# A change to a kernel

A Trainium2 kernel in raw Bass. Each change is traced through the code before it is run; then its result is given, and at the end why.

## The inputs

From the reference program:

~~~python
kernel_name = 'mk_conv_attn_hybrid_d4_conv_nchw512_r4_16571d'
~~~

The reference program's inputs, by name, type and shape:

~~~text
x: float32 [16, 128, 16, 16]
L0_conv_memory: float32 [256, 128]
L1_conv_w1: float32 [384, 128]
L1_conv_b1: float32 [384]
L1_conv_wa: float32 [128, 128]
L1_conv_ba: float32 [128]
L1_conv_wb: float32 [384, 128]
L1_conv_bb: float32 [384]
L1_conv_w2: float32 [128, 128]
L1_conv_b2: float32 [128]
L2_attn_wq: float32 [128, 128]
L2_attn_wk: float32 [128, 128]
L2_attn_wv: float32 [128, 128]
L2_attn_wo: float32 [128, 16]
L2_ffn_gate_w: float32 [16, 128]
L2_ffn_wg: float32 [16, 512, 128]
L2_ffn_wu: float32 [16, 512, 128]
L2_ffn_wd: float32 [16, 128, 512]
L2_ffn_swg: float32 [256, 128]
L2_ffn_swu: float32 [256, 128]
L2_ffn_swd: float32 [128, 256]
L3_attn_w_qkv: float32 [384, 128]
L3_attn_w_out: float32 [128, 128]
L3_ffn_W_router: float32 [128, 8]
L3_ffn_W1: float32 [8, 128, 512]
L3_ffn_b1: float32 [8, 512]
L3_ffn_W2: float32 [8, 512, 128]
L3_ffn_b2: float32 [8, 128]
~~~

## The kernel

This version passes the check below. Parts that the changes do not touch are left out, as marked.

~~~python
from contextlib import ExitStack
import concourse.bass as bass
from concourse import mybir
import numpy as np
F32 = mybir.dt.float32
BF16 = mybir.dt.bfloat16
I32 = mybir.dt.int32
U32 = mybir.dt.uint32
ALU = mybir.AluOpType
ACT = mybir.ActivationFunctionType
AX = mybir.AxisListType
P = 128
C = 128
B, HH, WW = 16, 16, 16
T = HH * WW
NT = B * T // P
MEM = 256
NH, HD = 8, 16
TOPK = 2
SLOTS = 80 * P
ROW = C + 1
# ... lines 22 to 27 left out
    def sb(self, name, shape, dt=F32):
        return self.ctx.enter_context(self.nc.sbuf_tensor(name, shape, dt))
    def ps(self, name, shape, dt=F32):
        return self.ctx.enter_context(self.nc.psum_tensor(name, shape, dt))
    def sem(self, name):
        self.sems.append(self.nc.alloc_semaphore(name))
        return self.sems[-1]
# ... lines 35 to 63 left out
def prepare_and_first_norm(nc, top, x, memory, keep):
    with ExitStack() as ctx:
# ... lines 66 to 78 left out
        block = ctx.enter_context(nc.Block())
        @block.sync
        def _(sp):
            sp.dma_start(mem_rows[:], memory.rearrange("(m p) c -> p m c", p=P)).then_inc(mem_in, 16)
            for i in range(4):
                sp.dma_start(keep.xc[:, 4 * i:4 * i + 4, :],
                             x[4 * i:4 * i + 4].rearrange("b c h w -> c b (h w)")).then_inc(x_in[i], 16)
        @block.gpsimd
        def _(pool):
            pool.memset(keep.ident[:], 0.0).then_inc(const_ready, 1)
            pool.memset(keep.group4[:], 0.25).then_inc(const_ready, 1)
            pool.memset(keep.ones[:], 1.0).then_inc(const_ready, 1)
            pool.wait_ge(const_ready, 3)
            pool.affine_select(out=keep.ident[:], in_=keep.ident[:], compare_op=ALU.not_equal, fill=1.0,
                               base=0, pattern=[[-1, P]], channel_multiplier=1).then_inc(const_ready, 1)
            v = keep.group4[:].rearrange("p (g k) -> p g k", k=4)
            pool.affine_select(out=v, in_=v, compare_op=ALU.is_ge, fill=0.0,
                               base=0, pattern=[[-4, 32], [0, 4]], channel_multiplier=1).then_inc(const_ready, 1)
            pool.wait_ge(const_ready, 5)
            pool.affine_select(out=v, in_=v, compare_op=ALU.is_ge, fill=0.0,
                               base=3, pattern=[[4, 32], [0, 4]], channel_multiplier=-1).then_inc(const_ready, 1)
        @block.scalar
        def _(act):
            act.wait_ge(mem_len, 2)
            act.activation(mem_norm[:, 2:4], mem_norm[:, 0:2], ACT.Sqrt).then_inc(mem_len, 1)
            norm_scalar(act, g)
# ... lines 105 to 127 left out
        def _(pe):
            pe.wait_ge(const_ready, 6)
            pe.wait_ge(mem_step, 2)
            for m in range(2):
                last = pe.transpose(ps_mem[:, m * P:(m + 1) * P], mem_rows[:, m, :], keep.ident[:])
            last.then_inc(mem_turned, 1)
            norm_tensor(pe, g, keep)
# ... lines 135 to 145 left out
        self.summed = s.sem(name + "_summed")
        self.step = s.sem(name + "_step")
        self.rstd = s.sem(name + "_rstd")
def norm_vector(dve, g, keep, eps=1e-5):
    for b in range(B):
        dve.bn_aggr(g.mv[:, b, :], keep.bn[:, b, :]).then_inc(g.aggregated, 1)
    dve.wait_ge(g.aggregated, B)
    mean, var = g.mv[:, :, 0], g.mv[:, :, 1]
    dve.tensor_tensor(g.sq[:], mean, mean, ALU.mult).then_inc(g.channel, 1)
    dve.tensor_copy(g.both[:, 0, :], mean).then_inc(g.channel, 1)
    dve.wait_ge(g.channel, 2)
    dve.tensor_tensor(g.both[:, 1, :], var, g.sq[:], ALU.add).then_inc(g.channel, 1)
    dve.wait_ge(g.summed, 1)
    dve.tensor_copy(g.group[:].rearrange("p a b -> p (a b)"), g.ps[:, 0:2 * B]).then_inc(g.step, 1)
    dve.wait_ge(g.step, 1)
    dve.tensor_tensor(g.sq[:], g.group[:, 0, :], g.group[:, 0, :], ALU.mult).then_inc(g.step, 1)
    dve.wait_ge(g.step, 2)
    dve.scalar_tensor_tensor(g.gvar[:], g.group[:, 1, :], eps, g.sq[:], ALU.add, ALU.subtract).then_inc(g.step, 1)
    dve.wait_ge(g.rstd, 1)
    dve.reciprocal(keep.rstd[:], g.gstd[:]).then_inc(g.step, 1)
    dve.wait_ge(g.step, 4)
    dve.scalar_tensor_tensor(keep.shift[:], g.group[:, 0, :], -1.0, keep.rstd[:], ALU.mult, ALU.mult).then_inc(g.step, 1)
def norm_scalar(act, g):
    act.wait_ge(g.step, 3)
    act.activation(g.gstd[:], g.gvar[:], ACT.Sqrt).then_inc(g.rstd, 1)
def norm_tensor(pe, g, keep):
# ... lines 172 to 178 stand in the diff
        sq = s.sb("sq", [P, 2, 2, P])
        length = s.sb("length", [P, 2, 2])
        best = s.sb("best", [P, 2, 2, 8])
        where = s.sb("where", [P, 2, 2, 8], U32)
        least = s.sb("least", [P, 2, 2])
        hit = s.sb("hit", [P, 2, 2])
        row = s.sb("row", [P, 2, 2, C])
        rowm = s.sb("rowm", [P, 2, 2, C])
# ... lines 187 to 193 stand in the diff
        normed = s.sem("l0_normed")
        squared = s.sem("l0_squared")
        similar = s.sem("l0_similar")
        len_ready = s.sem("l0_len_ready")
        peaked = s.sem("l0_peaked")
        indexed = s.sem("l0_indexed")
        least_ready = s.sem("l0_least_ready")
        hit_ready = s.sem("l0_hit_ready")
        gathered = [s.sem(f"l0_gathered{u}") for u in range(4)]
        masked = s.sem("l0_masked")
        turned = s.sem("l0_turned")
        added = s.sem("l0_added")
        bn_done = s.sem("l0_bn_done")
        block = ctx.enter_context(nc.Block())
        @block.scalar
        def _(act):
            def norm(b, u, early):
                if not early:
                    act.wait_ge(similar, b - 1)
                act.activation(xn[:, u].rearrange("p a b -> p (a b)"), keep.xc[:, b, :], ACT.Identity,
                               bias=keep.shift[:, bass.ds(b, 1)], scale=keep.rstd[:, bass.ds(b, 1)]).then_inc(normed, 1)
            def square(b, u, early):
                act.wait_ge(normed, b + 1)
                if not early:
                    act.wait_ge(similar, b - 1)
                act.activation(sq[:, u], xn[:, u], ACT.Square).then_inc(squared, 1)
# ... lines 220 to 229 left out
                pe.wait_ge(squared, b + 1)
                if not early:
                    pe.wait_ge(indexed, 2 * (b - 1))
                    pe.wait_ge(len_ready, b - 1)
                for h in range(2):
                    pe.matmul(ps_sim[u][:, h, :], xn[:, u, h, :], keep.mem_t[:], start=True, stop=True)
                for h in range(2):
                    last = pe.matmul(ps_len[u][:, h:h + 1], sq[:, u, h, :], keep.ones[:, 0:1], start=True, stop=True)
                last.then_inc(similar, 1)
            def turn(b, u, early):
                pe.wait_ge(masked, 2 * b + 2)
                if not early:
                    pe.wait_ge(added, b - 1)
                for h in range(2):
                    last = pe.transpose(ps_row[u][:, h * P:(h + 1) * P], rowm[:, u, h, :], keep.ident[:])
                last.then_inc(turned, 1)
            lagged(pe, B, 2, [(7, turn), (2, compare)])
            norm_tensor(pe, g, keep)
        @block.gpsimd
        def _(pool):
            def gather(b, u, early):
                pool.wait_ge(indexed, 2 * b + 2)
                if not early:
                    pool.wait_ge(masked, 2 * (b - 1))
                pool.sem_inc(keep.waited)
# ... lines 255 to 274 stand in the diff
                dve.wait_ge(similar, b + 1)
                if not early:
                    dve.wait_ge(hit_ready, b - 1)
                dve.sem_inc(keep.waited)
                for h in range(2):
                    dve.max(best[:, u, h, :], ps_sim[u][:, h, :]).then_inc(peaked, 1)
            def index(b, u, early):
                dve.wait_ge(peaked, 2 * b + 2)
                if not early:
                    dve.wait_ge(gathered[2 * u], 8 * (b - u))
                    dve.wait_ge(gathered[2 * u + 1], 8 * (b - u))
                dve.sem_inc(keep.waited)
                for h in range(2):
                    dve.max_index(where[:, u, h, :], best[:, u, h, :], ps_sim[u][:, h, :]).then_inc(indexed, 1)
            def threshold(b, u, early):
                dve.wait_ge(len_ready, b + 1)
                if not early:
                    dve.wait_ge(hit_ready, b - 1)
                dve.tensor_scalar(least[:, u, :], length[:, u, :], 1e-12, 0.8, ALU.max, ALU.mult).then_inc(least_ready, 1)
            def decide(b, u, early):
                dve.wait_ge(peaked, 2 * b + 2)
                dve.wait_ge(least_ready, b + 1)
                if not early:
                    dve.wait_ge(masked, 2 * (b - 1))
                dve.tensor_tensor(hit[:, u, :], best[:, u, :, 0], least[:, u, :], ALU.is_gt).then_inc(hit_ready, 1)
            def mask(b, u, early):
# ... lines 301 to 325 left out
def gates(nc, top, w1_rows, w1_t, b1, wa_t, ba, wb_t, bb, w2_t, b2, keep):
    with ExitStack() as ctx:
# ... lines 328 to 352 left out
        zeroed = s.sem("l1_zeroed")
# ... lines 354 to 364 left out
        block = ctx.enter_context(nc.Block())
# ... lines 366 to 368 left out
        def _(sp):
            for dst, src in ((w1t[:], w1_t), (wat[:], wa_t), (wbt[:], wb_t), (keep.w2t[:], w2_t),
                             (b1s[:], b1), (bas[:], ba),
                             (bbs[:], bb), (b2s[:], b2)):
                sp.dma_start(dst, src).then_inc(w_in, 16)
            sp.wait_ge(zeroed, 1)
            for k in range(2):
                for q in range(4):
                    sp.dma_start(keep.w1s[Q * q:Q * q + Q, BRANCH_SHIFT[k][q], :],
                                 w1_rows[k * C + Q * q:k * C + Q * q + Q, :]).then_inc(rows_in, 16)
            sp.dma_start(keep.w1s[:, STAY, :], w1_rows[2 * C:3 * C, :]).then_inc(rows_in, 16)
            sp.wait_ge(rows_in, 16 * 9)
        @block.gpsimd
        def _(pool):
            pool.memset(keep.w1s[:], 0.0).then_inc(zeroed, 1)
        @block.scalar
        def _(act):
            with act.Fori(0, B) as b:
                act.activation(pad[:, b, 1:17, 1:17], keep.xc[:, b, :].rearrange("p (h w) -> p h w", w=WW),
                               ACT.Identity, bias=keep.shift2[:, bass.ds(b, 1)],
                               scale=keep.rstd2[:, bass.ds(b, 1)]).then_inc(padded, 1)
            act.wait_ge(hid_ps, 1)
            act.activation(hidden[:], ps_hid[:, 0:B], ACT.Gelu, bias=bas[:, 0:1]).then_inc(hid_sb, 1)
            act.wait_ge(soft, 6)
            act.activation(gate[:], hat[:], ACT.Exp).then_inc(exped, 1)
        @block.vector
        def _(dve):
# ... lines 396 to 432 left out
            dve.wait_ge(soft, 10)
            for half, (a, b) in enumerate(((0, 1), (1, 0))):
                rows = slice(64 * half, 64 * half + 64)
                dve.tensor_copy(keep.gate[rows, 0, :], gate[rows, a, :]).then_inc(soft, 1)
                dve.tensor_copy(keep.gate[rows, 1, :], gate[rows, b, :]).then_inc(soft, 1)
            dve.tensor_copy(keep.gate[:, 2, :], gate[:, 2, :]).then_inc(soft, 1)
            dve.tensor_scalar(mixed[:], gate[:, 0, :], b1s[:, 0:1], None, ALU.mult).then_inc(soft, 1)
            for k in (1, 2):
                dve.wait_ge(soft, 15 + k)
                dve.scalar_tensor_tensor(mixed[:], gate[:, k, :], b1s[:, k:k + 1], mixed[:], ALU.mult, ALU.add).then_inc(soft, 1)
            dve.wait_ge(bias_ps, 1)
            dve.tensor_scalar(keep.zbias[:], ps_bias[:, 0:B], b2s[:, 0:1], None, ALU.add).then_inc(soft, 1)
        @block.tensor
        def _(pe):
            pe.wait_ge(w_in, 16 * 8)
            pe.wait_ge(summed, 11)
            for q in range(4):
                for k in range(3):
                    last = pe.matmul(ps_pool[Q * q:Q * q + Q, 0:B], w1t[:, k * C + Q * q:k * C + Q * q + Q],
                                     sums[:, BRANCH_SHIFT[k][q], :], start=(k == 0), stop=(k == 2))
            last.then_inc(pool_ps, 1)
            pe.wait_ge(pool_sb, 3)
            pe.matmul(ps_hid[:, 0:B], wat[:], pooled[:], start=True, stop=True).then_inc(hid_ps, 1)
            pe.wait_ge(hid_sb, 1)
            for k in range(3):
                last = pe.matmul(ps_hat[:, k * B:(k + 1) * B], wbt[:, k * C:(k + 1) * C], hidden[:], start=True, stop=True)
# ... lines 459 to 465 stand in the diff
        both = s.sb("both", [P, 2, 5, C])
        xnew = s.sb("xnew", [P, 2, 2, P])
        ps_both = [s.ps(f"ps_both{i}", [P, 2, 512]) for i in range(2)]
        ps_z = [s.ps(f"ps_z{i}", [P, 512]) for i in range(2)]
        ps_t = [s.ps(f"ps_t{i}", [P, 512]) for i in range(2)]
        gated = s.sem("cv_gated")
        joined = s.sem("cv_joined")
        copied = s.sem("cv_copied")
        shifted = s.sem("cv_shifted")
# ... lines 475 to 482 stand in the diff
                if not early:
                    dve.wait_ge(joined, b - 1)
                for k in range(3):
                    dve.tensor_scalar(w2g[:, u, k, :], keep.w2t[:], keep.gate[:, k, bass.ds(b, 1)], None,
                                      ALU.mult).then_inc(gated, 1)
            def add(b, u, early):
                dve.wait_ge(shifted, b + 1)
                if not early:
                    dve.wait_ge(turned, b - 1)
                dve.scalar_tensor_tensor(xnew[:, u].rearrange("p a b -> p (a b)"), ps_z[u][:, 0:T],
                                         keep.zbias[:, bass.ds(b, 1)], keep.xc[:, b, :], ALU.add, ALU.add).then_inc(added, 1)
            def count(b, u, early):
                dve.wait_ge(stored, b + 1)
                for h in range(2):
                    dve.bn_stats(keep.tbn[:, 2 * b + h, :], keep.t[:, 2 * b + h, :]).then_inc(counted, 1)
            lagged(dve, B, 2, [(7, count), (4, add), (0, gate)])
        @block.scalar
        def _(act):
            def copy(b, u, early):
                act.wait_ge(joined, b + 1)
                if not early:
                    act.wait_ge(shifted, b - 1)
                act.activation(both[:, u, 0:4, :], ps_both[u][:, 0, :].rearrange("p (a b) -> p a b", b=C), ACT.Copy).then_inc(copied, 1)
                act.activation(both[:, u, 4, :], ps_both[u][:, 1, 0:C], ACT.Copy).then_inc(copied, 1)
            def store(b, u, early):
                act.wait_ge(turned, b + 1)
                act.activation(keep.t[:, bass.ds(2 * b, 2), :], ps_t[u][:, 0:T].rearrange("p (a b) -> p a b", b=C),
                               ACT.Copy).then_inc(stored, 1)
            lagged(act, B, 2, [(6, store), (2, copy)])
        @block.tensor
        def _(pe):
# ... lines 514 to 529 left out
            def turn(b, u, early):
                pe.wait_ge(added, b + 1)
                if not early:
                    pe.wait_ge(stored, b - 1)
# ... lines 534 to 538 left out
    def __init__(self, s, keep, name, first=0, end=NT, eps=1e-5):
        self.keep, self.first, self.end, self.eps = keep, first, end, eps
# ... lines 541 to 561 left out
def soft_projections(nc, top, wqkv, wo, q_dram, keep):
    NG = 3 * NH
    with ExitStack() as ctx:
# ... lines 565 to 600 left out
        block = ctx.enter_context(nc.Block())
        @block.sync
        def _(sp):
            sp.dma_start(w[:], wqkv).then_inc(w_in, 16)
            sp.dma_start(wos[:], wo).then_inc(w_in, 16)
            for i in range(4):
                sp.wait_ge(unpacked, 3 * NT // 4 * (i + 1))
                part = slice(i * B * T // 4, (i + 1) * B * T // 4)
                sp.dma_start(q_dram[:, part], q_t[:, part]).then_inc(q_out, 16)
            sp.wait_ge(q_out, 64)
        @block.gpsimd
        def _(pool):
# ... lines 613 to 617 left out
            for n, (v, pat) in enumerate(((wod[:], [0, HD]), (keep.head8[:], None))):
                more = [pat] if pat else []
                pool.affine_select(out=v, in_=v, compare_op=ALU.is_ge, fill=0.0, base=0,
                                   pattern=[[-HD, NH]] + more, channel_multiplier=1).then_inc(spread, 1)
            pool.wait_ge(spread, 5)
            for n, (v, pat) in enumerate(((wod[:], [0, HD]), (keep.head8[:], None))):
                more = [pat] if pat else []
                pool.affine_select(out=v, in_=v, compare_op=ALU.is_ge, fill=0.0, base=HD - 1,
                                   pattern=[[HD, NH]] + more, channel_multiplier=-1).then_inc(spread, 1)
# ... lines 627 to 717 left out
QUARTER = 64
# ... lines 719 to 724 left out
def rosa_attention(nc, top, q_dram, keep):
    with ExitStack() as ctx:
# ... lines 727 to 730 left out
        iota = s.sb("a_iota", [P, T])
# ... lines 732 to 738 left out
        iota_i = held[3][:, 0:2, :].rearrange("p a b -> p (a b)").bitcast(I32)
# ... lines 740 to 764 left out
        block = ctx.enter_context(nc.Block())
# ... lines 766 to 813 left out
        def _(pe):
# ... lines 815 to 850 left out
            def weigh(q, m):
# ... lines 852 to 861 left out
                rows = slice(QUARTER * (q % 2), QUARTER * (q % 2) + QUARTER)
                for i in range(2):
                    b = 2 * m + i
                    for h in range(NH):
                        at = (NH * i + h) * (HD + 1)
                        for k in range(chunks[q]):
                            last = pe.matmul(ps_sum[rows, at:at + HD + 1], held[place[q][k]][:, :, NH * b + h],
# ... lines 869 to 926 left out
        def _(dve):
# ... lines 928 to 961 left out
            def scale(q, m):
                n = PAIRS * q + m
                rows = slice(QUARTER * (q % 2), QUARTER * (q % 2) + QUARTER)
                sums = sum_buffer(q, m)[rows, 0:2 * NH * (HD + 1)].rearrange("p (i h d) -> p i h d", i=2, d=HD + 1)
                dve.wait_ge(summed, n + 1)
                dve.reciprocal(inv[rows, n % 2], sums[:, :, :, HD]).then_inc(inverted, 1)
# ... lines 968 to 970 left out
                dve.tensor_tensor(o[rows, n % 2], sums[:, :, :, 0:HD],
                                  inv[rows, n % 2, :, :, None].to_broadcast([QUARTER, 2, NH, HD]), ALU.mult).then_inc(scaled, 1)
# ... lines 973 to 1012 left out
        def _(sp):
            for n in range(U):
                _, q, b, _ = units[n]
                if n >= 4:
                    wait_spread(sp, n - 4)
                at = T * b + QUARTER * q
                sp.dma_start(q_in[:, n % 4, :], q_dram[:, at:at + QUARTER]).then_inc(q_loaded[n % 4], 16)
        @block.gpsimd
        def _(pool):
            def position(r):
                if r >= 4:
                    pool.wait_ge(peaked, r - 3)
                pool.tensor_scalar(prior[:, r % 4, 0:r + 1], iota[:, 0:r + 1], 1.0 / (r + 1), None, ALU.mult).then_inc(prior_ready, 1)
            def add(q, m):
                n = PAIRS * q + m
                rows = slice(QUARTER * (q % 2), QUARTER * (q % 2) + QUARTER)
# ... lines 1029 to 1032 left out
                at = keep.t[rows, j:j + 3:2, :].rearrange("p i (h d) -> p i h d", d=HD)
                pool.tensor_tensor(at, at, o[rows, n % 2], ALU.add).then_inc(added, 1)
            pool.memset(z[:].rearrange("p a b c -> p (a b c)"), 0.0).then_inc(cleared, 1)
            pool.memset(y[:].rearrange("p a b -> p (a b)"), 0.0).then_inc(cleared, 1)
            pool.iota(iota_i, pattern=[[1, T]], base=0, channel_multiplier=0).then_inc(iota_ready, 1)
            pool.wait_ge(iota_ready, 1)
            pool.tensor_copy(iota[:], iota_i).then_inc(iota_ready, 1)
# ... lines 1040 to 1058 left out
LOT = 4
HID = 512
KC = HID // P
XR = 8
class Moe:
    def __init__(self, s, name, experts, swiglu):
        self.name, self.n, self.swiglu = name, experts, swiglu
        self.tiles = (B * T * TOPK // P + experts) // 2 * 2
# ... lines 1067 to 1071 left out
        self.slot = s.sb(f"{name}_slot", [P, NT, TOPK], U32)
        self.weight = s.sb(f"{name}_weight", [P, TOPK, NT])
        self.of_tile = s.sb(f"{name}_of_tile", [P, self.tiles], I32)
        self.up_in = [s.sem(f"{name}_up_in{i}") for i in range(2)]
        self.down_in = s.sem(f"{name}_down_in")
def load_experts(sp, m, up, down, b1=None, b2=None):
# ... lines 1078 to 1086 left out
def route(nc, top, m, router, loads, xn, keep):
    E, N = m.n, NT * m.n
    name = m.name
    with ExitStack() as ctx:
        s = Space(nc, ctx, keep.spent)
        def sb(what, shape, dt=F32):
            return s.sb(f"{name}_{what}", shape, dt)
        def sem(what):
            return s.sem(f"{name}_{what}")
# ... lines 1096 to 1099 left out
        pick = [sb(f"pick{k}", [P, NT, E]) for k in range(TOPK)]
# ... lines 1101 to 1107 left out
        slot_f = sb("slot_f", [P, NT, TOPK])
        order_i = sb("order_i", [P, E], I32)
        order = sb("order", [P, E])
        number_i = sb("number_i", [P, m.tiles], I32)
        number = sb("number", [P, m.tiles])
        before = sb("before", [P, P])
        count = sb("count", [P, E])
        whole_i = sb("whole_i", [P, E], I32)
# ... lines 1116 to 1128 left out
        block = ctx.enter_context(nc.Block())
        @block.sync
        def _(sp):
            sp.dma_start(w[:], router).then_inc(w_in, 16)
            loads(sp)
        @block.gpsimd
        def _(pool):
            for k in range(TOPK):
                pool.iota(xn[k][:, :, C].bitcast(I32), pattern=[[P, NT]], base=k * B * T, channel_multiplier=1).then_inc(numbered, 1)
            pool.memset(before[:], 1.0).then_inc(const, 1)
            pool.iota(order_i[:], pattern=[[1, E]], base=-64, channel_multiplier=0).then_inc(const, 1)
            pool.iota(number_i[:], pattern=[[1, m.tiles]], base=0, channel_multiplier=0).then_inc(const, 1)
            pool.wait_ge(const, 3)
            pool.affine_select(out=before[:], in_=before[:], compare_op=ALU.is_gt, fill=0.0, base=0,
                               pattern=[[1, P]], channel_multiplier=-1).then_inc(const, 1)
            pool.tensor_copy(order[:], order_i[:]).then_inc(const, 1)
            pool.tensor_copy(number[:], number_i[:]).then_inc(const, 1)
            def copy(n, u, early):
                pool.wait_ge(normed, LOT * (n + 1))
                pool.tensor_copy(xn[1][:, bass.ds(LOT * n, LOT), 0:C], xn[0][:, bass.ds(LOT * n, LOT), 0:C]).then_inc(copied, 1)
            in_turn(pool, NT // LOT, 2, copy)
        @block.scalar
        def _(act):
            def norm(j, u, early):
                act.activation(xn[0][:, j, 0:C], keep.t[:, j, :], ACT.Identity, bias=keep.tshift[:, bass.ds(j, 1)],
                               scale=keep.tscale[:, bass.ds(j, 1)]).then_inc(normed, 1)
            norm_of.root(act)
            act.wait_ge(norm_of.ready, 1)
            in_turn(act, NT, 2, norm)
            act.wait_ge(step, 2)
            act.activation(lg[:], lg[:], ACT.Exp).then_inc(exped, 1)
# ... lines 1160 to 1186 left out
        def _(dve):
# ... lines 1188 to 1215 left out
            for k in range(TOPK):
# ... lines 1217 to 1224 left out
            if not m.swiglu:
                then(dve.tensor_tensor(at[:], m.weight[:, 0, :], m.weight[:, 1, :], ALU.add))
                then(dve.reciprocal(inv[:], at[:]))
                then(dve.tensor_tensor(m.weight[:], m.weight[:], inv[:, None, :].to_broadcast([P, TOPK, NT]), ALU.mult))
# ... lines 1229 to 1251 left out
            for k in range(TOPK):
# ... lines 1253 to 1260 left out
def dispatch(nc, top, m, xs_dram, xn, shared, keep):
    with ExitStack() as ctx:
        s = Space(nc, ctx, keep.spent)
        sent = [s.sem(f"{m.name}_sent{i}") for i in range(4)]
        if shared is not None:
# ... lines 1266 to 1270 left out
            xs = s.sb("sh_xs", [P, 2, C])
# ... lines 1272 to 1282 left out
        block = ctx.enter_context(nc.Block())
        @block.gpsimd
        def _(pool):
            for j in range(NT):
                for k in range(TOPK):
                    n = TOPK * j + k
                    pool.indirect_dma_start(xs_dram, bass.IndirectOffsetOnAxis(m.slot[:, j, k:k + 1], 0),
                                            xn[k][:, j, :], None).then_inc(sent[n % 4], 16)
            for i in range(4):
                pool.wait_ge(sent[i], 16 * NT * TOPK // 4)
# ... lines 1293 to 1295 left out
        def _(sp):
            sp.dma_start(ws[:], up).then_inc(w_in, 16)
            sp.dma_start(wd[:], down).then_inc(w_in, 16)
        @block.scalar
        def _(act):
            def stage(j, u, early):
                if not early:
                    act.wait_ge(turned, j - 1)
                act.activation(xs[:, u, :], xn[0][:, j, 0:C], ACT.Copy).then_inc(staged, 1)
            def silu(j, u, early):
                act.wait_ge(upped, j + 1)
                if not early:
                    act.wait_ge(multiplied, j - 1)
                act.activation(act_g[:, u, :], ps_u[u][:, 0:H], ACT.Silu).then_inc(silued, 1)
            def h_out(j, u, early):
                act.wait_ge(h_turned, j + 1)
                if not early:
                    act.wait_ge(downed, j - 1)
                act.activation(ht[:, u], ps_h[u][:, 0:H].rearrange("p (a b) -> p a b", b=P), ACT.Copy).then_inc(ht_ready, 1)
            lagged(act, NT, 2, [(0, stage), (4, silu), (6, h_out)])
        @block.vector
        def _(dve):
            def x_out(j, u, early):
                dve.wait_ge(turned, j + 1)
                if not early:
                    dve.wait_ge(upped, j - 1)
                dve.tensor_copy(xt[:, u, :], ps_x[u][:, 0:P]).then_inc(xt_ready, 1)
            def multiply(j, u, early):
                dve.wait_ge(silued, j + 1)
                if not early:
                    dve.wait_ge(h_turned, j - 1)
                dve.tensor_tensor(hid[:, u, :], act_g[:, u, :], ps_u[u][:, H:2 * H], ALU.mult).then_inc(multiplied, 1)
            def add(j, u, early):
                dve.wait_ge(downed, j + 1)
                dve.tensor_tensor(keep.t[:, j, :], keep.t[:, j, :], ps_y[u][:, 0:C], ALU.add).then_inc(added, 1)
            lagged(dve, NT, 2, [(2, x_out), (4, multiply), (8, add)])
        @block.tensor
        def _(pe):
            def turn(j, u, early):
# ... lines 1335 to 1337 left out
                pe.transpose(ps_x[u][:, 0:P], xs[:, u, :], keep.ident[:]).then_inc(turned, 1)
# ... lines 1339 to 1361 left out
def experts(nc, top, m, xs_dram, ys_dram, keep):
    name, M = m.name, m.tiles
    with ExitStack() as ctx:
        s = Space(nc, ctx, keep.spent)
        xin = s.sb(f"{name}_xin", [P, XR, ROW])
# ... lines 1367 to 1379 left out
        stored = [s.sem(f"{name}_stored{i}") for i in range(XR)]
# ... lines 1381 to 1385 left out
        block = ctx.enter_context(nc.Block())
# ... lines 1387 to 1394 left out
        def _(sp):
            def load(j, u, early):
                if not early:
                    sp.wait_ge(stored[u], 16 // XR * (j - u))
                sp.dma_start(xin[:, u, :], xs_dram[bass.ds(j * P, P), :]).then_inc(loaded[u], 16)
            in_turn(sp, M, XR, load)
        @block.gpsimd
        def _(pool):
            def store(j, u, early):
                pool.wait_ge(y_ready, j + 1)
                pool.sem_inc(keep.waited)
                pool.indirect_dma_start(ys_dram, bass.IndirectOffsetOnAxis(xin[:, u, C:C + 1].bitcast(U32), 0),
                                        yout[:, u, :], None).then_inc(stored[u], 16)
# ... lines 1408 to 1418 left out
            for u in range(XR):
                pool.wait_ge(stored[u], 16 * M // XR)
# ... lines 1421 to 1448 left out
        def _(act):
            def place(j, u, early):
                e = expert(act, j)
                if again(j, 2):
                    act.wait_ge(upped, j - 1)
                act.activation(w_up[0][:, u % 2, :], m.up[0][:, e, :], ACT.Copy).then_inc(placed[0], 1)
                if again(j, 4):
                    act.wait_ge(downed, j - 3)
                act.activation(w_down[:, u % 4], m.down[:, e], ACT.Copy).then_inc(down_placed, 1)
            def silu(j, u, early):
                act.wait_ge(upped, j + 1)
                if again(j, 2):
                    act.wait_ge(ht_ready, j - 1)
                act.activation(act_g[:, u % 2, :], ps_up[0][u % 2][:], ACT.Silu).then_inc(silued, 1)
            weights_in(act)
            lagged(act, M, XR, ([(3, silu)] if m.swiglu else []) + [(1, place)])
        @block.vector
        def _(dve):
# ... lines 1467 to 1489 left out
            def y_out(j, u, early):
                dve.wait_ge(downed, j + 1)
                if again(j, XR):
                    dve.wait_ge(stored[u], 16 // XR * (j - u))
# ... lines 1494 to 1500 left out
def fetch(sp, ys_dram, y, n, done):
    rows = ys_dram[0:TOPK * B * T, :].rearrange("(k n i p) c -> n k p i c", k=TOPK, i=LOT, p=P)
    for k in range(TOPK):
        sp.dma_start(y[:, :, k, :], rows[n, k]).then_inc(done[k], 16)
def combine(nc, top, m, ys_dram, keep, tiles=NT, out=None):
    name = m.name
    with ExitStack() as ctx:
        s = Space(nc, ctx, keep.spent)
        y = s.sb(f"{name}_y", [P, 4, LOT, TOPK, C])
        fetched = [[s.sem(f"{name}_fetched{u}_{k}") for k in range(TOPK)] for u in range(4)]
        added = s.sem(f"{name}_added")
        counted = s.sem(f"{name}_counted")
        if out is not None:
# ... lines 1514 to 1517 left out
            stored = [s.sem(f"out_stored{i}") for i in range(4)]
        block = ctx.enter_context(nc.Block())
        @block.sync
        def _(sp):
            for n in range(tiles // LOT):
                if n >= 4:
                    sp.wait_ge(added, TOPK * LOT * (n - 3))
                fetch(sp, ys_dram, y[:, n % 4], n, fetched[n % 4])
            if out is None:
                return
            def store(b, u, early):
                sp.wait_ge(copied, b + 1)
                sp.dma_start(out[b].rearrange("c h w -> c (h w)"), image[:, u, :]).then_inc(stored[u], 16)
            in_turn(sp, B, 4, store)
            for u in range(4):
                sp.wait_ge(stored[u], 16 * B // 4)
        @block.vector
        def _(dve):
            for n in range(tiles // LOT):
                for k in range(TOPK):
                    dve.wait_ge(fetched[n % 4][k], 16 * (n // 4 + 1))
                    for i in range(LOT):
                        j = LOT * n + i
                        if k:
                            dve.wait_ge(added, TOPK * LOT * n + i + 1)
                        dve.scalar_tensor_tensor(keep.t[:, j, :], y[:, n % 4, i, k, :], m.weight[:, k, j:j + 1],
                                                 keep.t[:, j, :], ALU.mult, ALU.add).then_inc(added, 1)
                if out is None:
                    for i in range(LOT):
                        j = LOT * n + i
                        dve.wait_ge(added, TOPK * LOT * n + LOT + i + 1)
                        dve.bn_stats(keep.tbn[:, j, :], keep.t[:, j, :]).then_inc(counted, 1)
# ... lines 1550 to 1552 left out
        def _(pe):
            for b in range(B):
                pe.wait_ge(added, TOPK * LOT * (b // 2 + 1))
                if b >= 4:
                    pe.wait_ge(copied, b - 3)
                for h in range(2):
                    last = pe.transpose(ps_t[b % 4][:, h * P:(h + 1) * P], keep.t[:, 2 * b + h, :], keep.ident[:])
                last.then_inc(turned, 1)
        @block.scalar
        def _(act):
            def copy(b, u, early):
                act.wait_ge(turned, b + 1)
                if not early:
                    act.wait_ge(stored[u], 4 * (b - u))
                act.activation(image[:, u, :], ps_t[u][:, 0:T], ACT.Copy).then_inc(copied, 1)
            in_turn(act, B, 4, copy)
UN = 6
def timetable(eng, parts):
    most = max(lag + (UN - 1 if each else 0) for lag, each, _ in parts)
    span = 2 * UN
    first = -(-(most + span) // span) * span
    def step(base, u, static):
        for lag, each, body in parts:
            ahead, i = divmod(u - lag, UN)
            if not each and i:
                continue
            if static:
                if 0 <= ahead < B:
                    body(ahead, i, ahead % 2, ahead < 2)
            else:
                body(base + ahead, i, ahead % 2, False)
    for n in range(first):
        step(0, n, True)
    with eng.Fori(first // span, B // 2) as k:
        for u in range(span):
# ... lines 1588 to 1594 stand in the diff
        s = Space(nc, ctx, keep.spent)
        wqk_s = s.sb("c_wqk", [P, 2 * C])
        wv_s = s.sb("c_wv", [P, C])
        wout_s = s.sb("c_wout", [P, C])
        ident_b = s.sb("c_ident_b", [P, P], BF16)
        mask = s.sb("c_mask", [P, 2, 512], BF16)
        xn = s.sb("c_xn", [P, 2, 2, C])
        xt = s.sb("c_xt", [P, 2, T])
        q = s.sb("c_q", [P, 2, T])
        k_ = s.sb("c_k", [P, 2, T])
        kx = s.sb("c_kx", [P, 2, NH, T])
        vx = s.sb("c_vx", [P, 2, 2, NH, HD + 1])
        peak = s.sb("c_peak", [P, 2, 4])
        e = s.sb("c_e", [P, 3, 512])
        pt = s.sb("c_pt", [P, 2, 512])
        inv = s.sb("c_inv", [P, 2, 2 * NH])
        on = s.sb("c_on", [P, 2, 2 * NH, HD])
        ot = s.sb("c_ot", [P, 2, 2, P])
        ps_x = s.ps("c_ps_x", [P, 512])
        ps_qk = s.ps("c_ps_qk", [P, 512])
        ps_v = s.ps("c_ps_v", [P, 512])
        ps_o = s.ps("c_ps_o", [P, 512])
        ps_s = [s.ps(f"c_ps_s{i}", [P, 512]) for i in range(2)]
        ps_t = [s.ps(f"c_ps_t{i}", [P, 512]) for i in range(2)]
        (w_in, const, normed, turned, xt_ready, qk_done, v_done, qk_out, v_out, kx_ready, scored, peaked, centred,
         exped, e_turned, back_act, back_dve, weighed, inverted, o_ready, o_turned, ot_ready, y_done, added) = (
# ... lines 1621 to 1625 left out
        rows = s.sb("c_rows", [P, 2, LOT, TOPK, C])
        fetched = [[s.sem(f"c_fetched{u}_{k}") for k in range(TOPK)] for u in range(2)]
        taken = s.sem("c_taken")
        late_counted = s.sem("c_late_counted")
        early_norm = TokenNorm(s, keep, "norm3", 0, EARLY)
        late_norm = TokenNorm(s, keep, "norm3_late", EARLY, NT)
        block = ctx.enter_context(nc.Block())
# ... lines 1633 to 1637 left out
        def _(sp):
            for dst, src in ((wqk_s, wqk), (wv_s, wv), (wout_s, wout)):
                sp.dma_start(dst[:], src).then_inc(w_in, 16)
            for n in range(LATE // LOT):
                if n >= 2:
                    sp.wait_ge(taken, TOPK * LOT * (n - 1))
                fetch(sp, ys_dram, rows[:, n % 2], EARLY // LOT + n, fetched[n % 2])
        @block.gpsimd
        def _(pool):
# ... lines 1647 to 1650 left out
            pool.affine_select(out=mask[:, 0, :].rearrange("p (a b) -> p a b", b=P), in_=mask[:, 0, :].rearrange("p (a b) -> p a b", b=P),
                               compare_op=ALU.is_ge, fill=-1e30, base=0, pattern=[[0, 4], [-1, P]],
                               channel_multiplier=1).then_inc(const, 1)
            pool.affine_select(out=mask[:, 1, :].rearrange("p (a b) -> p a b", b=T), in_=mask[:, 1, :].rearrange("p (a b) -> p a b", b=T),
                               compare_op=ALU.is_ge, fill=-1e30, base=P, pattern=[[0, 2], [-1, T]],
                               channel_multiplier=1).then_inc(const, 1)
# ... lines 1657 to 1664 left out
        def _(act):
            def norm(b, i, u, early):
                if not early:
                    act.wait_ge(turned, b - 1)
                if isinstance(b, int) and b == EARLY // 2 - 1:
# ... lines 1670 to 1704 left out
        def _(dve):
# ... lines 1706 to 1748 left out
            def take_late(b, i, u, early):
                n = UN * b + i if isinstance(b, int) else LATE
                if n < LATE:
                    j = EARLY + n
                    for k in range(TOPK):
                        dve.wait_ge(fetched[n // LOT % 2][k], 16 * (n // LOT // 2 + 1))
                        if n or k:
                            dve.wait_ge(taken, TOPK * n + k)
                        dve.scalar_tensor_tensor(keep.t[:, j, :], rows[:, n // LOT % 2, n % LOT, k, :], m.weight[:, k, j:j + 1],
                                                 keep.t[:, j, :], ALU.mult, ALU.add).then_inc(taken, 1)
                    dve.wait_ge(taken, TOPK * (n + 1))
# ... lines 1760 to 1838 left out
                    pe.wait_ge(added, b)
                for h in range(2):
                    last = pe.matmul(ps_v[:, h * C:(h + 1) * C], ot[:, u, h, :], wout_s[:], start=True, stop=True)
                last.then_inc(y_done, 1)
            pe.wait_ge(w_in, 48)
            pe.wait_ge(const, 5)
            timetable(pe, [(19, False, project_o), (1, False, turn_x), (3, False, project), (7, True, score),
                           (9, True, turn_e), (11, True, weigh), (18, False, turn_o)])
class Keep:
    pass
def hybrid(nc, a, out):
    q_dram = nc.dram_tensor("q_scratch", [P, B * T], F32, kind="Internal").ap()
    xs_drams = [nc.dram_tensor(f"xs_scratch{i}", [SLOTS, ROW], F32, kind="Internal").ap() for i in range(2)]
    ys_dram = nc.dram_tensor("ys_scratch", [TOPK * B * T + SLOTS, C], F32, kind="Internal").ap()
    with ExitStack() as ctx:
        keep = Keep()
        keep.spent = []
        s = Space(nc, ctx, keep.spent)
        keep.ident = s.sb("ident", [P, P])
        keep.ones = s.sb("ones", [P, P])
        keep.waited = s.sem("waited")
        keep.t = s.sb("tokens", [P, NT, C])
        keep.tbn = s.sb("tbn", [P, NT, 6])
        keep.tscale = s.sb("tscale", [P, NT])
        keep.tshift = s.sb("tshift", [P, NT])
        keep.head8 = s.sb("head8", [P, NH])
# ... lines 1865 to 1870 stand in the diff
            keep.rstd, keep.shift, keep.rstd2, keep.shift2 = (
                s.sb(x, [P, B]) for x in ("rstd", "shift", "rstd2", "shift2"))
            keep.pad = s.sb("pad", [P, B, HH + 2, WW + 2])
            keep.w1s = s.sb("w1s", [P, 5, C])
            keep.w2t = s.sb("w2t_sb", [P, C])
# ... lines 1876 to 1884 stand in the diff
            keep.vp = s.sb("vp", [P, NT, NH, HD + 1])
            soft_projections(nc, s, a["r_qkv"], a["r_wo"], q_dram, keep)
            rosa_attention(nc, s, q_dram, keep)
        reuse_semaphores(nc, keep.spent)
        def expert_layer(name, xs_dram, n, swiglu, router, loads, shared, finish):
            with ExitStack() as layer:
                own = Space(nc, layer, keep.spent)
                m = Moe(own, name, n, swiglu)
                with ExitStack() as rows:
                    space = Space(nc, rows, keep.spent)
                    xn = [space.sb(f"{name}_xn{k}", [P, NT, ROW]) for k in range(TOPK)]
                    route(nc, own, m, router, lambda sp: load_experts(sp, m, *loads), xn, keep)
                    dispatch(nc, own, m, xs_dram, xn, shared, keep)
                experts(nc, own, m, xs_dram, ys_dram, keep)
                finish(own, m)
        def into_attention(s, m):
            combine(nc, s, m, ys_dram, keep, tiles=EARLY)
            reuse_semaphores(nc, keep.spent)
            causal_attention(nc, s, a["c_qk"], a["c_v"], a["c_out"], m, ys_dram, keep)
        expert_layer("m2", xs_drams[0], 16, True, a["m2_router"], ([a["m2_gate"], a["m2_up"]], a["m2_down"]),
                     (a["m2_shared_up"], a["m2_shared_down"]), into_attention)
        expert_layer("m3", xs_drams[1], 8, False, a["m3_router"], ([a["m3_w1"]], a["m3_w2"], a["m3_b1"], a["m3_b2"]), None,
                     lambda s, m: combine(nc, s, m, ys_dram, keep, out=out))
def kernel(x, L0_conv_memory, L1_conv_w1, L1_conv_b1, L1_conv_wa, L1_conv_ba, L1_conv_wb, L1_conv_bb, L1_conv_w2,
           L1_conv_b2, L2_attn_wq, L2_attn_wk, L2_attn_wv, L2_attn_wo, L2_ffn_gate_w, L2_ffn_wg, L2_ffn_wu, L2_ffn_wd,
           L2_ffn_swg, L2_ffn_swu, L2_ffn_swd, L3_attn_w_qkv, L3_attn_w_out, L3_ffn_W_router, L3_ffn_W1, L3_ffn_b1,
# ... lines 1911 to 1920 left out
    arrays = {
        "x": lay(x), "memory": lay(L0_conv_memory),
# ... lines 1923 to 1942 left out
~~~

## The check

Each version is built for the chip and then run in the instruction-level simulator with its race detector on. The run must end, and the outputs must be finite and agree with the reference within bounds. A version can fail by a data race, a semaphore race, a deadlock, NaN or inf, wrong values, a read of memory that it has not written, or a refusal by the build. The simulator fills memory that was never written with NaN and refuses most reads of bytes that still belong to an earlier tile.

## Change 1, to the kernel above

~~~diff
--- before.py
+++ after.py
@@ -172,7 +172,12 @@
     pe.wait_ge(g.channel, 3)
     pe.matmul(g.ps[:, 0:2 * B], keep.group4[:], g.both[:].rearrange("p a b -> p (a b)"),
               start=True, stop=True).then_inc(g.summed, 1)
-def memory_lookup(nc, top, memory, xs_drams, keep):
+def fill_slots(sp, xs_dram, empty, stored):
+    rows = xs_dram.rearrange("(n p) c -> p n c", p=P)
+    for i in range(0, SLOTS // P, 8):
+        sp.dma_start(rows[:, i:i + 8], empty[:, i:i + 8]).then_inc(stored, 16)
+    sp.wait_ge(stored, 16 * (SLOTS // P // 8))
+def memory_lookup(nc, top, memory, xs_dram, keep):
     with ExitStack() as ctx:
         s = Space(nc, ctx, keep.spent)
         xn = s.sb("xn", [P, 2, 2, P])
@@ -187,7 +192,6 @@
         ps_sim = [s.ps(f"ps_sim{i}", [P, 2, MEM]) for i in range(2)]
         ps_len = [s.ps(f"ps_len{i}", [P, 512]) for i in range(2)]
         ps_row = [s.ps(f"ps_row{i}", [P, 512]) for i in range(2)]
-        zero = s.sb("zero", [P, SLOTS // P, ROW])
         zeroed = s.sem("slots_zeroed")
         slots_stored = s.sem("slots_stored")
         g = norm_space(nc, s, "gn1")
@@ -255,20 +259,14 @@
                 for h in range(2):
                     pool.indirect_dma_start(row[:, u, h, :], None, memory,
                                             bass.IndirectOffsetOnAxis(where[:, u, h, 0:1], 0)).then_inc(gathered[2 * u + h], 16)
-            pool.memset(zero[:].rearrange("p a b -> p (a b)"), 0.0).then_inc(zeroed, 1)
+            pool.memset(keep.empty[:].rearrange("p a b -> p (a b)"), 0.0).then_inc(zeroed, 1)
             pool.wait_ge(zeroed, 1)
-            pool.iota(zero[:, :, C].bitcast(I32), pattern=[[P, SLOTS // P]], base=TOPK * B * T, channel_multiplier=1).then_inc(zeroed, 1)
+            pool.iota(keep.empty[:, :, C].bitcast(I32), pattern=[[P, SLOTS // P]], base=TOPK * B * T, channel_multiplier=1).then_inc(zeroed, 1)
             lagged(pool, B, 2, [(4, gather)])
         @block.sync
         def _(sp):
             sp.wait_ge(zeroed, 2)
-            n = 0
-            for xs in xs_drams:
-                rows = xs.rearrange("(n p) c -> p n c", p=P)
-                for i in range(0, SLOTS // P, 8):
-                    sp.dma_start(rows[:, i:i + 8], zero[:, i:i + 8]).then_inc(slots_stored, 16)
-                    n += 1
-            sp.wait_ge(slots_stored, 16 * n)
+            fill_slots(sp, xs_dram, keep.empty, slots_stored)
         @block.vector
         def _(dve):
             def peak(b, u, early):
@@ -459,7 +457,7 @@
             last.then_inc(hat_ps, 1)
             pe.wait_ge(soft, 18)
             pe.matmul(ps_bias[:, 0:B], keep.w2t[:], mixed[:], start=True, stop=True).then_inc(bias_ps, 1)
-def shifted_convolution(nc, top, keep):
+def shifted_convolution(nc, top, xs_dram, keep):
     with ExitStack() as ctx:
         s = Space(nc, ctx, keep.spent)
         w2g = s.sb("w2g", [P, 2, 3, C])
@@ -475,8 +473,12 @@
         added = s.sem("cv_added")
         turned = s.sem("cv_turned")
         stored = s.sem("cv_stored")
+        slots_stored = s.sem("cv_slots_stored")
         counted = s.sem("cv_counted")
         block = ctx.enter_context(nc.Block())
+        @block.sync
+        def _(sp):
+            fill_slots(sp, xs_dram, keep.empty, slots_stored)
         @block.vector
         def _(dve):
             def gate(b, u, early):
@@ -1588,7 +1590,7 @@
             step(2 * k, u, False)
     for n in range(B * UN, B * UN + most + 1):
         step(0, n, True)
-EARLY = 12
+EARLY = 8
 LATE = NT - EARLY
 def causal_attention(nc, top, wqk, wv, wout, m, ys_dram, keep):
     with ExitStack() as ctx:
@@ -1865,6 +1867,7 @@
         with ExitStack() as conv:
             s = Space(nc, conv, keep.spent)
             keep.xc = s.sb("xc", [P, B, T])
+            keep.empty = s.sb("empty", [P, SLOTS // P, ROW])
             keep.group4 = s.sb("group4", [P, P])
             keep.bn = s.sb("bn", [P, B, 6])
             keep.mem_t = s.sb("mem_t", [P, MEM])
@@ -1876,9 +1879,9 @@
             keep.gate = s.sb("gates", [P, 3, B])
             keep.zbias = s.sb("zbias", [P, B])
             prepare_and_first_norm(nc, s, a["x"], a["memory"], keep)
-            memory_lookup(nc, s, a["memory"], xs_drams, keep)
+            memory_lookup(nc, s, a["memory"], xs_drams[0], keep)
             gates(nc, s, a["w1"], a["w1_t"], a["b1"], a["wa_t"], a["ba"], a["wb_t"], a["bb"], a["w2_t"], a["b2"], keep)
-            shifted_convolution(nc, s, keep)
+            shifted_convolution(nc, s, xs_drams[1], keep)
         with ExitStack() as attention:
             s = Space(nc, attention, keep.spent)
             keep.k_t = s.sb("k_t", [P, B * T])
~~~

### Trace

1. The hunks in order:
- `fill_slots` is new: ten DMAs from `empty` into one `xs_dram`, then a wait. `memory_lookup` takes one DRAM tensor.
- The local `zero` buffer and its allocation go.
- The Pool memset and iota write `keep.empty`, and SP calls `fill_slots`.
- `shifted_convolution` takes `xs_dram`, gains semaphore `cv_slots_stored` and an SP block.
- `EARLY` goes from 12 to 8, so `LATE` goes from 20 to 24.
- `keep.empty` is allocated in the `conv` scope.
- Call sites pass `xs_drams[0]` and `xs_drams[1]`.

2. Count of fills. `SLOTS // P` is 80, so `range(0, 80, 8)` gives i = 0, 8, ..., 72, which is 10 DMAs. The wait is `16 * (80 // 8)` = 160, the full total. The Trainium skill's DMA page says that only the full count means all data has landed, and 160 is reachable only when all ten finish. The removed code waited for 320 over two tensors; each half now has its own semaphore and its own wait.

3. Who writes `keep.empty`? Pool does `pool.memset(keep.empty...)` to `zeroed` = 1, waits for it, then the iota takes `zeroed` to 2. SP in the lookup waits `zeroed, 2` before the first read at i = 0. In the convolution SP has no wait. The same SP queue passed `zeroed` >= 2 earlier in its program and stood through 160 of `slots_stored`, so the bytes were written before the second set is issued. The iota writes column `C` = 128 of each row, inside ROW = 129, and its base does not depend on the tensor. Does anything overwrite `empty` between? It is held by the `conv` stack, and gates and the convolution allocate beside it. No printed line writes it again.

4. Does the second fill land before its consumers? `xs_drams[1]` is used by layer m3, long after. SP waits 160 before leaving its part of the convolution block. The first tensor is filled in the lookup, before m2. The semaphore `cv_slots_stored` comes from the same `s.sem` as its neighbours, and only SP uses it.

5. Space. `empty` takes 80 * 129 * 4 = 41280 bytes per partition. Printed `conv` buffers: xc 16384, group4 512, bn 384, mem_t 1024, four norms 256, pad 20736, w1s 2560, w2t 512, gates 192, zbias 64. With empty these make 83904. Outer buffers: tokens 16384, ident and ones 1024, tbn 768, scales 256, head8 32, giving 18464. The sum is 102368 bytes. The convolution adds w2g 3072, both 5120 and xnew 2048. The limit is near 208 KiB. The lookup had `zero` live already. Some allocations of gates are left out, but about 100 KiB stands free there.

6. `EARLY` = 8 in `combine`. `tiles // LOT` is 2: n = 0 and 1, tiles 0 to 7. `added` ends at 16 and `fetched[0..1]` at 16. TokenNorm "norm3" covers 0 to 8. Tiles 0 to 7 feed images b = 0 to 3, with two token tiles each.

7. Fetches in `causal_attention`. `range(LATE // LOT)` is n = 0..5, source index `EARLY // LOT + n` = 2..7, in range of 8. At n = 2 SP waits `taken` >= 8, at n = 5 it waits 32. DVE at take 20 waits `fetched[1]` for 16 * (5 // 2 + 1) = 48, and lots 1, 3, 5 supply 48. The indices are consistent.

8. Where do the takes lie in the timetable? `take_late` computes `n = UN * b + i` for an integer `b`, with UN = 6, one take per step. Tiles n = 0..23 need 24 steps, so with lag 0 the last is in step 23; with any larger lag it is later. Before the change the last was n = 19, with lag 0 in step 19. The static prologue with PE's largest lag 19 has `first` = ceil(31 / 12) * 12 = 36 steps, so 24 takes should still fit in a static prologue of that size. No take is lost by that count.

9. Where does ScalarE meet the late statistics? `norm` holds `if isinstance(b, int) and b == EARLY // 2 - 1:`; its body is left out, and `late_norm` must have its ScalarE root before images past the early ones are normalised. `TokenNorm` shows `norm_of.root(act)` in `route` as that part. PE's `turn_x` has lag 1 with `each` False, so the norm feeding it fits lag 0. Old: b = 5, step 30, eleven steps after the last take if that has lag 0. New: b = 3, step 18, while the last take is in step 23 or later. ScalarE would wait in step 18 for statistics that DVE can finish only at step 23 or later.

10. Can DVE reach step 23 while ScalarE stands at step 18? PE's lags are score 7, `turn_e` 9, weigh 11, each step one unit. `turn_e` transposes `e`, which needs `exped` from ScalarE. In step 22 PE turns unit 13; its exponential sits between lags 7 and 9, so in ScalarE's steps 20 to 22, after the block. DVE has `back_dve` copies and peaks for the same units: a copy between `turn_e` and weigh at step 23 is of unit 12 to 14. Those units are exponentiated by ScalarE in step 19 or later. ScalarE, VectorE queues are strict FIFO by the Trainium skill's PSUM page, so neither can step around its blocked instruction.

11. Could buffering rescue it? `ps_s` has two banks, `e` three slots, `pt` two. Five steps of run-ahead, 18 to 23, exceed all of these; likely even the peak for a unit waits for a score whose bank ScalarE must first release. So DVE stops about step 20 or 21, the takes for tiles 29 to 31 are not issued, the late statistics stay incomplete, and ScalarE never leaves step 18. At `EARLY` = 12 the same test gives, with lag 0, takes done by step 19 against a block at step 30, which is free of the cycle.

12. Weighing. The `empty` rework closes: the riskiest new read, SP's unguarded read in the convolution, is covered by SP's earlier `sp.wait_ge(zeroed, 2)`. The fault lies in `EARLY = 8`: ScalarE's late root at step 18 against DVE's last take at step 23 or later, a cycle through the exponential that does not depend on timing. The root's body and DVE's part list are not printed, which leaves some doubt. The forecast is a deadlock.

Verdict before the run: it deadlocks (chance of passing: 14 in 100).

### Result

The version deadlocked.

~~~text
DeadlockException: Deadlock detected!
simulate(): machine quiescent with 8 timeline(s) still parked — deadlock:
  Core 0: ACT waits for DVE, DVE waits for PE, PE waits for ACT.
  The program has branches, so an instruction said to be still to come may never run.
  Core 0: ACT is stuck at I-12229 (Activation, kernel.py:1675): norm3_late_ready (Sem144) is 0 and must be >= 1. DVE I-12955 (TensorScalarPtr, kernel.py:563) would add 1, but comes 110 instructions after I-12790, where DVE is stuck.
  Core 0: DVE is stuck at I-12790 (TensorReduce, kernel.py:1724): c_scored (Sem114) is 12 and must be >= 13. PE I-13516 (Matmult, kernel.py:1807) would add 1, but comes 8 instructions after I-13505, where PE is stuck; 35 more instructions would add to it.
  Core 0: PE is stuck at I-13505 (EventSemaphore, just before kernel.py:1843): c_ot_ready (Sem125) is 0 and must be >= 1. ACT I-12237 (Activation, kernel.py:1699) would add 1, but comes 5 instructions after I-12229, where ACT is stuck; 7 more instructions would add to it.
  Core 0: PL is stuck at I-12138 (EventSemaphore, just before kernel.py:1663): c_qk_out (Sem111) is 6 and must be >= 8. ACT I-12250 (Activation, kernel.py:1682) would add 1, but comes 12 instructions after I-12229, where ACT is stuck; 9 more instructions would add to it.
  ... the rest is left out
~~~

## Trying a fix

Steps 9 to 11 found this fault. ACT holds at norm3_late_ready 0 of 1; DVE, at c_scored 12 of 13, stands 110 instructions before the update; PE lacks c_ot_ready from ACT. The repair must put the last late take before ACT's root: `EARLY = 8` is the faulty line.

~~~diff
--- before.py
+++ after.py
@@ -1591,5 +1591,5 @@
     for n in range(B * UN, B * UN + most + 1):
         step(0, n, True)
-EARLY = 8
+EARLY = 12
 LATE = NT - EARLY
 def causal_attention(nc, top, wqk, wv, wout, m, ys_dram, keep):
~~~

With 12, the takes are n = 0 to 19 and ACT meets its wait for `norm3_late_ready` at b = 5, step 30, the split that the passing kernel used. `combine` covers three lots and the late fetch five, source lots 3 to 7. The fills of both tensors stay as the change has them, and `keep.empty` already built. The remaining risk is a fault in layer m3, which reads the second filled tensor and which the stopped run never reached; its 160 count and the block order speak against one. Chance of passing: 95 in 100.

The patched version passed the check.

The run confirms that restoring the boundary removes the cycle and that the fills of both tensors, the first used in layer m2 and the second in layer m3, pass in simulation; the patched version was not run on a chip. The step numbers of the try rest on ScalarE's and VectorE's part lists, which are left out. It cures the fault, but gives up a part of the change, the smaller early share. "must put the last late take before ACT's root" is too strict: DVE need only be able to reach that take, and the update of `norm3_late_ready` after it, while ACT waits. No run tested a smaller `EARLY` with ACT's wait moved.

## Why change 1 failed

An engine's waits stand in program order, a rule that comes from the code; the PSUM page of the Trainium skill gives strict FIFO queues for ScalarE and VectorE. A producer may stand later in the timetable than the wait on it only as far as its engine can run while the waiting engine is stopped.

The real link is shorter than the trace's. TensorE is in step 19, whose first part, `project_o` (lag 19), needs image 0's output from ScalarE. `score` (lag 7) of unit 12 stands behind it in the same step, so VectorE lacks that score and cannot go on to the last takes. Pool's wait is only a consequence.

At the old boundary, if both parts have lag 0, the last take came in step 19 and ScalarE's wait for the late statistics about eleven steps later, which protected these lines. The two lags and the branch's body are left out, so these places are likely, not shown. No timing breaks the cycle, so a chip would hang too (not run).

The trace in hindsight. The forecast was right. Steps 8 and 9 decided it. The cycle's middle was misplaced. Step 11, "even the peak for a unit waits for a score whose bank ScalarE must first release": that bank is VectorE's to release, by `centred`, and TensorE is held earlier, by `c_ot_ready`. Step 12, "a cycle through the exponential": the reported link from TensorE to ScalarE is `c_ot_ready`, in `project_o` at step 19. Steps 9 and 12 place ScalarE's block at the root; the message has it at line 1675, outside `TokenNorm`, in a wait for `norm3_late_ready`, which VectorE raises. Steps 9 to 11 rested on left-out bodies and guessed lags for `exped` and `back_dve`. The patched version keeps the whole `keep.empty` rework, and its pass bears out steps 2 to 5 in simulation.

To carry over. When a constant moves a boundary in a software-pipelined timetable, compute for old and new value the step of the last producer and the step of the in-order wait on it, then check whether the producer's engine can get that far while the waiting engine is stopped.
